# A change to a kernel

A Trainium2 kernel in raw Bass. Each change is traced through the code before it is run; then its result is given, and at the end why.

## The reference

~~~python
import numpy as np
import jax
import jax.numpy as jnp
def _softmax(x, axis=-1):
    return jax.nn.softmax(x, axis=axis)
def _gelu(x):
    return jax.nn.gelu(x, approximate=True)
def _silu(x):
    return jax.nn.silu(x)
def _sigmoid(x):
    return jax.nn.sigmoid(x)
def _layernorm(x, axis=-1, eps=1e-05):
    m = jnp.mean(x, axis=axis, keepdims=True)
    v = jnp.var(x, axis=axis, keepdims=True)
    return (x - m) / jnp.sqrt(v + eps)
def _scatter_add(tgt, idx, src, axis=0):
    return tgt.at[idx].add(src)
def _segment_sum(src, seg, n):
    return jax.ops.segment_sum(src, seg, n)
kernel_name = 'mk_adj_preln_d1_adj_r2_eeea70'
def setup_inputs(seed: int=0):
    np.random.seed(seed)
    _w = jnp.asarray
    def _rec_inputs():
        import jax
        import jax.numpy as jnp
        _gk = jax.random.key(seed)
        x = -0.0005207 + 1.001 * jax.random.normal(jax.random.fold_in(_gk, 1), (4096, 128), jnp.float32)
        _a = jax.random.bernoulli(jax.random.fold_in(_gk, 2), 0.00195312, (4096, 4096))
        adj = _a.astype(jnp.int32)
        return (x, adj)
    x, adj = _rec_inputs()
    def _L0_gnn_setup():
        import jax, jax.numpy as jnp
        import numpy as np
        ALPHA = 0.2
        MASK_VAL = -9000000000000000.0
        key = jax.random.key(seed)
        k1, k2, k3, k4 = jax.random.split(key, 4)
        N, Fin, Fout = (4096, 128, 128)
        h = jax.random.normal(k1, (N, Fin), dtype=jnp.float32)
        adj = jax.random.randint(k2, (N, N), 0, 2, dtype=jnp.int32)
        W = jax.random.normal(k3, (Fin, Fout), dtype=jnp.float32) * 0.06
        a = jax.random.normal(k4, (2 * Fout, 1), dtype=jnp.float32) * 0.06
        return {'h': h, 'adj': adj, 'W': W, 'a': a}
    _L0_gnn_all = _L0_gnn_setup()
    _L0_gnn_in = {k: v for k, v in _L0_gnn_all.items() if k in ('W', 'a')}
    del _L0_gnn_all
    return {'x': x, 'adj': adj, 'L0_gnn_W': _L0_gnn_in['W'], 'L0_gnn_a': _L0_gnn_in['a']}
def reference(x, adj, L0_gnn_W, L0_gnn_a):
    import jax
    import jax.numpy as jnp
    def _L0_gnn_ref(h, adj, W, a):
        import jax, jax.numpy as jnp
        import numpy as np
        ALPHA = 0.2
        MASK_VAL = -9000000000000000.0
        Fout = W.shape[1]
        Wh = h @ W
        a1, a2 = (a[:Fout, 0], a[Fout:, 0])
        e = (Wh @ a1)[:, None] + (Wh @ a2)[None, :]
        e = jnp.where(e > 0, e, ALPHA * e)
        e = jnp.where(adj > 0, e, MASK_VAL)
        attention = jax.nn.softmax(e, axis=1)
        h_prime = attention @ Wh
        return jax.nn.elu(h_prime)
    h = jnp.maximum(_layernorm(x, axis=-1), 0.0)
    x = x + _L0_gnn_ref(h, adj, L0_gnn_W, L0_gnn_a)
    return x
_drawn_inputs = setup_inputs
def setup_inputs(seed=0):
    import zlib
    import numpy as np
    out = dict(_drawn_inputs(seed))
    spreads = {}
    factors = {}
    for name, (base, spread) in spreads.items():
        noise = np.random.default_rng([zlib.crc32(name.encode()), seed]).standard_normal(out[name].shape)
        drawn = base * np.exp(spread * noise) if base else spread * noise
        out[name] = jnp.asarray(drawn.astype(out[name].dtype))
    for name, factor in factors.items():
        out[name] = (out[name] * factor).astype(out[name].dtype)
    return out
~~~

## The kernel

This version passes the check below. Parts that the changes do not touch are left out, as marked.

~~~python
from contextlib import ExitStack
import math
import concourse.bass as bass
from concourse import mybir
ALU = mybir.AluOpType
ACT = mybir.ActivationFunctionType
AX = mybir.AxisListType
F32 = mybir.dt.float32
F16 = mybir.dt.float16
BF16 = mybir.dt.bfloat16
I32 = mybir.dt.int32
U32 = mybir.dt.uint32
U8 = mybir.dt.uint8
P = 128
BT = 4
BLOCK = BT * P
CT = 2 * BT
CHUNK = CT * P
EPS = 1e-5
ALPHA = 0.2
B = 1.0 - ALPHA
LOG_WEIGHT = 7.5 * math.log(2.0)
LOG_VALUE = 10.0 * math.log(2.0)
SEED = 2.0 ** -50
WEIGHT_RANGE = (0.6, 60000.0)
VALUE_SQUARES = 60000.0 ** 2
VALUE_RMS = 4.0
MASKED = 9e15
RING = 4
WORDS = 4
PT = 3
def bass_graph_attention(nc: bass.Bass, x: bass.AP, adj: bass.AP, w: bass.AP, a: bass.AP, out: bass.AP):
    N, F = x.shape
    T = N // P
    NB = N // BLOCK
    G = NB // 2
    C = N // CHUNK
    U = NB
    V = F + 1
    W2 = F + 2
    VP = 160
    LO, HI = 0, 1
    BANKS = ((0, 3), (3, 6), (6, 8))
    assert F == P and w.shape == (F, F) and N == 4096
    x_v = x.rearrange("(b p q) f -> b p q f", p=P, q=BT)
    out_v = out.rearrange("(c b p q) f -> c p b q f", b=2, p=P, q=BT)
    adj_v = adj.rearrange("(c b p q) (u j) -> c b u p q j", b=2, p=P, q=BT, j=BLOCK)
    adj_rows_v = adj.rearrange("(b p q) j -> b p q j", p=P, q=BT)
    out_rows_v = out.rearrange("(b p q) f -> b p q f", p=P, q=BT)
    with ExitStack() as ctx:
        def sb(name, shape, dt):
            return ctx.enter_context(nc.sbuf_tensor(name, shape, dt))
        def ps(name, shape, dt):
            return ctx.enter_context(nc.psum_tensor(name, shape, dt))
        def sem(name):
            return ctx.enter_context(nc.semaphore(name))
        x_sb = sb("x_sb", [P, T, F], F32)
        raw = sb("raw", [P, RING, CT, BLOCK], I32)
        mask = sb("mask", [P, RING, CT, BLOCK], U8)
        words = sb("words", [P, WORDS, CHUNK], F32)
        g_row = sb("g_row", [P, N], F32)
        val = sb("val", [P, T, 2, VP], F16)
        wh_sb = sb("wh_sb", [P, T, W2], F32)
        h_t = sb("h_t", [P, 4, BLOCK], F32)
        hn = sb("hn", [P, 2, BT, F], F32)
        v32 = sb("v32", [P, 2, CT, F], F32)
        num = sb("num", [P, CT, V], F32)
        hp = sb("hp", [P, CT, F], F32)
# ... lines 69 to 74 left out
        ident_b = sb("ident_b", [P, P], BF16)
# ... lines 76 to 88 left out
        gq_word = sb("gq_word", [P, 2, T], F32)
# ... lines 90 to 98 left out
        general = sb("general", [1, 1], I32)
        slot = [raw[:, s].rearrange("p t j -> p (t j)") for s in range(RING)]
        adj_rows = slot[1]
        score = slot[2].bitcast(F32)
        keep = slot[3].bitcast(F32)
        weights_t = keep.rearrange("p (t i) -> p t i", i=P)
        f2_row = g_row[:]
        row_max = sb("row_max", [P, 2], F32)
        row_sum = sb("row_sum", [P, 2], F32)
        x_tile, res_tile, hp_tile, pos_tile, neg_tile = hn[:, 0, 0], hn[:, 0, 1], hn[:, 0, 2], hn[:, 0, 3], hn[:, 1, 0]
        acc = ps("acc", [P, 4, 512], F32)
        mask_t = ps("mask_t", [P, 2, 2, 512], F32)
        aux = acc[:, 3, :]
        words_h = words[:].bitcast(F16).rearrange("p s (i e) -> p s i e", e=2)
        gq_word_h = gq_word[:].bitcast(F16).rearrange("p u (t e) -> p u t e", e=2)
        mask_pairs = mask[:].bitcast(BF16).rearrange("p s t (j h) -> p s t j h", h=2)
        maskt_pairs = mask_t[:].bitcast(BF16)
        maskt_bytes = mask_t[:].bitcast(U8).rearrange("p s h (i e) -> p s h i e", e=2)
        def acc_tile(t):
            return acc[:, t // PT, (t % PT) * V:(t % PT + 1) * V]
        def acc_bank(k):
            t0, t1 = BANKS[k]
            return acc[:, k, 0:(t1 - t0) * V].rearrange("p (t v) -> p t v", v=V)
        def projected(bank, n):
            return bank[:, 0:n * W2].rearrange("p (t f) -> p t f", f=W2)
        def group(g):
            return slice(g * CT, (g + 1) * CT)
        def turned_bank(b):
            return mask_t[:, 1, b % 2, :]
        x_in = [sem(f"x_in{b}") for b in range(NB)]
        w_in = sem("w_in")
        raw_in = [[sem(f"raw_in{s}_{k}") for k in range(2)] for s in range(RING)]
        first_bytes = sem("first_bytes")
        act_bytes = sem("act_bytes")
        turned = sem("turned")
        words_ready = sem("words_ready")
        words_free = sem("words_free")
        acc_done = sem("acc_done")
        acc_free = sem("acc_free")
        ident_ready = sem("ident_ready")
        consts = sem("consts")
        warm_ready = sem("warm_ready")
        dve_chain = sem("dve_chain")
        mean_in = sem("mean_in")
        var_ready = sem("var_ready")
# ... lines 144 to 180 left out
        out_done = sem("out_done")
# ... lines 182 to 192 left out
        gen_exp = sem("gen_exp")
        gen_turned = sem("gen_turned")
        gen_copied = sem("gen_copied")
        gen_prod = sem("gen_prod")
        gen_neg = sem("gen_neg")
        gen_elu = sem("gen_elu")
        gen_res = sem("gen_res")
        gen_out = sem("gen_out")
        GEN_STEPS = 10
        OUT_DMAS = C - 1 + 4
        block = ctx.enter_context(nc.Block())
        def wait_bank(engine, c, k):
            if k < 2:
                engine.wait_ge(acc_done, 2 * c + k + 1)
            else:
                engine.wait_ge(words_free, U * BT * (c + 1))
        @block.sync
        def _(sp):
            def load_x(b):
                sp.dma_start(x_sb[:, b * BT:(b + 1) * BT, :], x_v[b]).then_inc(x_in[b], 16)
            def load_raw(n, k):
                sp.dma_start(raw[:, n % RING, k * BT:(k + 1) * BT], adj_v[n // U, k, n % U]).then_inc(raw_in[n % RING][k], 16)
            for b in range(4):
                load_x(b)
            load_raw(0, 0)
            for b in range(4, 6):
                load_x(b)
            load_raw(0, 1)
            for b in range(6, NB):
                load_x(b)
            for n in range(1, C * U):
                for k in range(2):
                    if n == RING and k == 0:
                        sp.wait_ge(first_bytes, 1)
                    elif n >= RING:
                        sp.wait_ge(act_bytes, 2 * (n - RING) + k)
                    load_raw(n, k)
            last = x_sb[:, (C - 1) * CT:C * CT]
            sp.wait_ge(last_res, 1)
            sp.dma_start(out_v[C - 1, :, 0, 0:3], last[:, 0:3]).then_inc(out_done, 16)
            sp.wait_ge(last_res, 2)
            sp.dma_start(out_v[C - 1, :, 0, 3:4], last[:, 3:4]).then_inc(out_done, 16)
            sp.dma_start(out_v[C - 1, :, 1, 0:2], last[:, 4:6]).then_inc(out_done, 16)
            sp.wait_ge(last_res, 3)
            sp.dma_start(out_v[C - 1, :, 1, 2:4], last[:, 6:8]).then_inc(out_done, 16)
            sp.wait_ge(general_ready, 1)
            with sp.If(sp.value_load(general[0:1, 0:1], min_val=0, max_val=1) > 0):
                sp.wait_ge(out_done, 16 * OUT_DMAS)
                with sp.Fori(0, NB) as b:
                    with sp.Fori(0, BT) as q:
                        sp.wait_ge(gen_res, b * BT + q + 1)
                        sp.nop(nofuse=True)
                        sp.dma_start(adj_rows, adj_rows_v[bass.ds(b, 1), :, bass.ds(q, 1)].rearrange("g p q j -> (g p q) j")
                                     ).then_inc(gen_in, 16)
                        sp.dma_start(x_tile, x_v[bass.ds(b, 1), :, bass.ds(q, 1)].rearrange("g p q f -> (g p q) f")
                                     ).then_inc(gen_in, 16)
                        sp.wait_ge(gen_res, b * BT + q + 2)
                        sp.nop(nofuse=True)
                        sp.dma_start(out_rows_v[bass.ds(b, 1), :, bass.ds(q, 1)].rearrange("g p q f -> (g p q) f"), res_tile
                                     ).then_inc(gen_out, 16)
                        sp.wait_ge(gen_out, (b * BT + q + 1) * 16)
                        sp.nop(nofuse=True)
            sp.wait_ge(out_done, 16 * OUT_DMAS)
        @block.gpsimd
        def _(pool):
            nc.gpsimd.memset(ident[:], 0.0).then_inc(ident_ready, 1)
            pool.wait_ge(ident_ready, 1)
            nc.gpsimd.affine_select(out=ident[:], in_=ident[:], compare_op=ALU.not_equal, fill=1.0, base=0,
                                    pattern=[[-1, P]], channel_multiplier=1).then_inc(ident_ready, 1)
            pool.wait_ge(ident_ready, 2)
            nc.gpsimd.tensor_copy(ident_b[:], ident[:]).then_inc(ident_ready, 1)
            nc.gpsimd.memset(ones[:], 1.0)
            nc.gpsimd.memset(seed_row[:], SEED).then_inc(consts, 1)
            pool.sem_inc(hp_ready, 1)
            def inverse_deviation(i, t0, t1):
                pool.wait_ge(var_ready, i + 1)
                nc.gpsimd.tensor_tensor(half_rstd[:, t0:t1], var4[:, t0:t1], minus_half[:, 0:t1 - t0], ALU.pow).then_inc(rstd_ready, 1)
            def centre(b):
                pool.wait_ge(mean_in, b // 2 + 2)
                pool.wait_ge(ht_ps, b - 1)
                for q in range(2, BT):
                    t = b * BT + q
                    last = nc.gpsimd.tensor_scalar(hn[:, b % 2, q], x_sb[:, t], -2.0, twice[:, t:t + 1], ALU.mult, ALU.add)
                last.then_inc(hn_pool, 1)
            def weigh(g):
                pool.wait_ge(z_ready, 2)
                if g == 2:
                    pool.wait_ge(vl_first, 2)
                if g == 3:
                    pool.wait_ge(vl_ready, 1)
                nc.gpsimd.tensor_tensor(v32[:, g % 2], wh_sb[:, group(g), 0:F],
                                        dv[:, group(g)].unsqueeze(2).broadcast_to([P, CT, F]), ALU.mult).then_inc(v32_ready, 1)
                pool.wait_ge(vh_ready, g + 2)
                nc.gpsimd.tensor_tensor(val[:, group(g), 1, 0:F], v32[:, g % 2], val[:, group(g), 0, 0:F], ALU.subtract
                                        ).then_inc(vl_ready, 1)
# ... lines 288 to 296 left out
            total = v32[:, 0]
            nc.gpsimd.tensor_tensor(total, wh_sb[:, group(0), 0:F], wh_sb[:, group(1), 0:F], ALU.add).then_inc(wh_sum, 1)
            for g in range(2, G):
                pool.wait_ge(wh_sum, g - 1)
                nc.gpsimd.tensor_tensor(total, total, wh_sb[:, group(g), 0:F], ALU.add).then_inc(wh_sum, 1)
            for i, n in enumerate((4, 2, 1)):
                pool.wait_ge(wh_sum, G - 1 + i)
                nc.gpsimd.tensor_tensor(total[:, 0:n], total[:, 0:n], total[:, n:2 * n], ALU.add).then_inc(wh_sum, 1)
            def tail(c):
                pool.wait_ge(rz_ready, c + 1)
                nc.gpsimd.tensor_tensor(hp[:], num[:, :, 0:F], rz[:].unsqueeze(2).broadcast_to([P, CT, F]), ALU.mult
                                        ).then_inc(hp_ready, 1)
                pool.wait_ge(hp_ready, c + 2)
                pool.nop(nofuse=True)
                nc.gpsimd.tensor_scalar(neg[:], hp[:], 0.0, None, ALU.min).then_inc(neg_ready, 1)
                pool.wait_ge(pos_ready, c + 1)
                nc.gpsimd.tensor_tensor(hp[:], hp[:], x_sb[:, group(c)], ALU.add).then_inc(sum_ready, 1)
                pool.wait_ge(res_ready, c + 1)
            pool.wait_ge(squares_ready, G)
            for c in range(C - 1):
                tail(c)
            nc.gpsimd.tensor_scalar(hp[:], x_sb[:, (C - 1) * CT:C * CT], -1.0, None, ALU.add).then_inc(less_one, 1)
            pool.drain().then_inc(pool_done, 1)
        @block.scalar
        def _(act):
# ... lines 322 to 325 left out
            def centre(b):
                act.wait_ge(mean_in, b + 1 if b < 2 else b // 2 + 2)
                if b >= 2:
                    act.wait_ge(ht_ps, b - 1)
                for q in range(2) if b >= 2 else range(2, BT):
                    t = b * BT + q
                    last = nc.scalar.activation(hn[:, b % 2, q], x_sb[:, t], ACT.Identity, scale=-2.0, bias=twice[:, t:t + 1])
                last.then_inc(hn_act, 1)
            def rectify(b):
                act.wait_ge(ht_ps, b + 1)
                if b >= 4:
                    act.wait_ge(wh_ps, 3 * (b // 2 - 2) + 3)
                nc.scalar.activation(h_t[:, b % 4], turned_bank(b), ACT.Relu, scale=-1.0).then_inc(ht_ready, 1)
            def exponentials(g0, g1):
                act.wait_ge(wh_ready, 3 * g1)
                tt = slice(g0 * CT, g1 * CT)
                f1, f2 = (wh_sb[:, tt, F + u] for u in range(2))
                for row, f, scale, bias in ((gq[:, 0, tt], f1, -B, log_weight), (gq[:, 1, tt], f2, B, log_weight),
                                            (dv[:, tt], f2, ALPHA, log_value)):
                    nc.scalar.activation(row, f, ACT.Exp, scale=scale, bias=bias[:, 0:1]).then_inc(exps_ready, 1)
            def high_values(g, t0, t1):
                if g == 0:
                    act.wait_ge(v32_first, t1 // BT)
                else:
                    act.wait_ge(v32_ready, g)
                nc.scalar.copy(val[:, g * CT + t0:g * CT + t1, 0, 0:F], v32[:, g % 2, t0:t1]).then_inc(vh_ready, 1)
            def to_bytes(c, u, k):
                n = c * U + u
                act.wait_ge(raw_in[u % RING][k], (2 * c + u // RING + 1) * 16)
                if n >= RING:
                    act.wait_ge(turned, n - RING + 1)
                nc.scalar.activation(mask[:, u % RING, k * BT:(k + 1) * BT], raw[:, u % RING, k * BT:(k + 1) * BT], ACT.Sigmoid,
                                     scale=64.0, bias=step_bias[:, 0:1]).then_inc(act_bytes, 1)
            def row_copy(g, k):
                act.wait_ge(spread_ps, 2 * g + k + 1)
                nc.scalar.copy(g_row[:, g * CHUNK + k * 512:g * CHUNK + (k + 1) * 512], mask_t[:, 0, k, :] if g == 0 else aux
                               ).then_inc(grow_ready, 1)
            def square(g):
                if g >= 1:
                    act.wait_ge(squares_ready, g)
                nc.scalar.activation(neg[:], val[:, group(g), 0, 0:F], ACT.Square, accum_out=squares[:, g:g + 1]
                                     ).then_inc(squares_ready, 1)
            centre(0)
# ... lines 369 to 408 left out
            act.wait_ge(vh_ready, 2 + G - 1)
            for g in range(G):
                square(g)
            def tail(c):
                act.wait_ge(neg_ready, c + 1)
                nc.scalar.activation(hp[:], hp[:], ACT.Relu).then_inc(pos_ready, 1)
                nc.scalar.activation(neg[:], neg[:], ACT.Exp).then_inc(ex_ready, 1)
            def store(c):
                act.wait_ge(res_ready, c + 1)
                act.dma_start(out_v[c].rearrange("p b q f -> p b (q f)"),
                              x_sb[:, group(c)].rearrange("p (b q) f -> p b (q f)", b=2)).then_inc(out_done, 16)
            for c in range(1, C):
                for u in range(6):
                    for k in range(2):
                        to_bytes(c, u, k)
                tail(c - 1)
                for u in range(6, U):
                    for k in range(2):
                        to_bytes(c, u, k)
                store(c - 1)
            nc.scalar.activation(warm[:], warm[:], ACT.Exp).then_inc(warm_ready, 1)
            act.drain().then_inc(act_done, 1)
            for k, (t0, t1) in enumerate(BANKS):
                act.wait_ge(last_rz, k + 1)
                if k < len(BANKS) - 1:
                    for t in range(t0, t1):
                        last = nc.scalar.activation(pos[:, t], num[:, t, 0:F], ACT.Relu, scale=rz[:, t:t + 1])
                    last.then_inc(last_pos, 1)
                for t in range(t0, t1):
                    last = nc.scalar.activation(neg[:, t], num[:, t, 0:F], ACT.Exp, scale=rz[:, t:t + 1])
                last.then_inc(last_ex, 1)
            act.wait_ge(general_ready, 1)
            with act.If(act.value_load(general[0:1, 0:1], min_val=0, max_val=1) > 0):
                act.sem_inc(gen_row, 1)
                with act.Fori(0, T) as t:
                    act.wait_ge(gen_spread, t + 1)
                    nc.scalar.copy(f2_row[:, bass.ds(t * P, P)], acc[:, 1, 0:P]).then_inc(gen_row, 1)
                with act.Fori(0, T) as t:
                    act.wait_ge(gen_max, t + 1)
                    nc.scalar.activation(score, score, ACT.Exp, bias=row_max[:, 1:2], accum_out=row_sum[:, 0:1]
# ... lines 449 to 452 left out
        def _(dve):
            links = [0]
            def link(ins):
                links[0] += 1
                ins.then_inc(dve_chain, 1)
                dve.wait_ge(dve_chain, links[0])
# ... lines 459 to 463 left out
            def row_halves(b):
                dve.wait_ge(x_in[b], 16)
                for t in range(b * BT, (b + 1) * BT):
                    last = nc.vector.bn_stats(stats[:, t, :], x_sb[:, t, :])
                return last
            def moments(i, t0, t1):
                tt = slice(t0, t1)
                nc.vector.tensor_tensor(twice[:, tt], stats[:, tt, 1], stats[:, tt, 4], ALU.add).then_inc(mean_in, 1)
                link(nc.vector.tensor_tensor(apart[:, tt], stats[:, tt, 1], stats[:, tt, 4], ALU.subtract))
                nc.vector.scalar_tensor_tensor(spread_sq[:, tt], stats[:, tt, 2], F * EPS, stats[:, tt, 5], ALU.add, ALU.add)
                link(nc.vector.tensor_tensor(apart[:, tt], apart[:, tt], apart[:, tt], ALU.mult))
                nc.vector.scalar_tensor_tensor(var4[:, tt], spread_sq[:, tt], 4.0 / F, apart[:, tt], ALU.mult, ALU.add
                                               ).then_inc(var_ready, 1)
            def centre(b):
                dve.wait_ge(mean_in, b + 1)
                for q in range(2):
                    t = b * BT + q
                    last = nc.vector.tensor_scalar(hn[:, b % 2, q], x_sb[:, t], -2.0, twice[:, t:t + 1], ALU.mult, ALU.add)
                last.then_inc(hn_dve, 1)
            def keep_projected(g, k):
                t0, t1 = BANKS[k]
                tt = slice(g * CT + t0, g * CT + t1)
                dve.wait_ge(wh_ps, 3 * g + k + 1)
                dve.wait_ge(rstd_ready, g + 2 if g else 1 + (t1 > BT))
                nc.vector.tensor_tensor(wh_sb[:, tt], projected(acc[:, k, :], t1 - t0),
                                        half_rstd[:, tt].unsqueeze(2).broadcast_to([P, t1 - t0, W2]), ALU.mult).then_inc(wh_ready, 1)
            def make_words(g0, g1, exps):
                tt = slice(g0 * CT, g1 * CT)
                dve.wait_ge(exps_ready, exps - 1)
                link(nc.vector.tensor_scalar(gq_hi[:, :, tt].bitcast(U32), gq[:, :, tt].bitcast(U32), 0xFFFFE000, None,
                                             ALU.bitwise_and))
                nc.vector.tensor_copy(gq_word_h[:, :, tt, HI], gq_hi[:, :, tt]).then_inc(word_ready, 1)
                nc.vector.tensor_tensor(gq_word_h[:, :, tt, LO], gq[:, :, tt], gq_hi[:, :, tt], ALU.subtract).then_inc(word_ready, 1)
            def split_weights_sums(g0, g1, exps):
                tt = slice(g0 * CT, g1 * CT)
                dve.wait_ge(exps_ready, exps)
                link(nc.vector.tensor_copy(val[:, tt, 0, F], dv[:, tt]))
                nc.vector.tensor_tensor(val[:, tt, 1, F], dv[:, tt], val[:, tt, 0, F], ALU.subtract).then_inc(z_ready, 1)
            def first_values(k):
                tt = slice(k * BT, (k + 1) * BT)
                dve.wait_ge(exps_ready, 3)
                nc.vector.tensor_tensor(v32[:, 0, tt], wh_sb[:, tt, 0:F], dv[:, tt].unsqueeze(2).broadcast_to([P, BT, F]), ALU.mult
                                        ).then_inc(v32_first, 1)
            def first_low_values(k):
                tt = slice(k * BT, (k + 1) * BT)
                dve.wait_ge(vh_ready, k + 1)
                nc.vector.tensor_tensor(val[:, tt, 1, 0:F], v32[:, 0, tt], val[:, tt, 0, 0:F], ALU.subtract).then_inc(vl_first, 1)
            def weights(c, u, q):
                n = c * U + u
                if q % 2 == 0:
                    if q == 0:
                        dve.wait_ge(turned, n + 1)
                if n >= 1:
                    dve.wait_ge(words_free, 4 * n + q - WORDS + 1)
                t = u * BT + q
                nc.vector.scalar_tensor_tensor(words[:, q], g_row[:, c * CHUNK:(c + 1) * CHUNK], gq_word[:, 1, t:t + 1],
                                               maskt_bytes[:, u % 2, q // 2, :, q % 2], ALU.max, ALU.mult).then_inc(words_ready, 1)
            def take_sums(c):
                dve.wait_ge(hp_ready, c + 1)
                for k, (t0, t1) in enumerate(BANKS):
                    wait_bank(dve, c, k)
                    nc.vector.tensor_tensor(num[:, t0:t1], acc_bank(k), seed_row[:].unsqueeze(1).broadcast_to([P, t1 - t0, V]), ALU.add
                                            ).then_inc(acc_free, 1)
                dve.wait_ge(acc_free, 3 * c + 3)
                nc.vector.reciprocal(rz[:], num[:, :, F]).then_inc(rz_ready, 1)
            def result(c):
                dve.wait_ge(ex_ready, c + 1)
                dve.wait_ge(sum_ready, c + 1)
                nc.vector.scalar_tensor_tensor(x_sb[:, group(c)], neg[:], -1.0, hp[:], ALU.add, ALU.add
                                               ).then_inc(res_ready, 1)
            for b in range(2):
                link(row_halves(b))
                moments(b, b * BT, (b + 1) * BT)
                centre(b)
            row_halves(2)
            link(row_halves(3))
            moments(2, CT, 2 * CT)
            for k in range(3):
                keep_projected(0, k)
            dve.wait_ge(raw_in[0][0], 16)
            nc.vector.tensor_scalar(mask[:, 0, 0:BT], raw[:, 0, 0:BT], 0, None, ALU.is_gt).then_inc(first_bytes, 1)
            make_words(0, 1, 3)
            first_values(0)
            split_weights_sums(0, 1, 3)
            row_halves(4)
            link(row_halves(5))
            moments(3, 2 * CT, 3 * CT)
            first_low_values(0)
            first_values(1)
# ... lines 553 to 567 left out
            for u in range(1, U):
                for q in range(BT):
# ... lines 570 to 573 left out
                    if (u, q) == (7, 2):
                        dve.wait_ge(mean_ps, 1)
                        dve.wait_ge(consts, 6)
                        nc.vector.tensor_scalar(seed_row[:, 0:F], aux[:, 0:F], SEED / N, None, ALU.mult).then_inc(mean_ready, 1)
                    weights(0, u, q)
            dve.wait_ge(mean_ready, 1)
# ... lines 580 to 589 left out
            W = 2 * T
# ... lines 591 to 597 left out
            def last_result(k):
                t0, t1 = BANKS[k]
                dve.wait_ge(last_ex, k + 1)
                nc.vector.scalar_tensor_tensor(x_sb[:, last + t0:last + t1], neg[:, t0:t1], 1.0, hp[:, t0:t1], ALU.min, ALU.add
                                               ).then_inc(last_res, 1)
# ... lines 603 to 618 left out
            dve.wait_ge(check_ps, 1)
            nc.vector.tensor_scalar(outside[:, 0:1], aux[0:1, 0:1], P * (W + G) - 0.5, None, ALU.is_lt)
            link(nc.vector.tensor_scalar(outside[:, 1:2], aux[0:1, 1:2], N * F * VALUE_RMS ** 2, None, ALU.is_lt))
            link(nc.vector.tensor_tensor(general[:], outside[:, 0:1], outside[:, 1:2], ALU.max))
            dve.wait_ge(act_done, 1)
            dve.wait_ge(pool_done, 1)
            dve.drain().then_inc(general_ready, 1)
            with dve.If(dve.value_load(general[0:1, 0:1], min_val=0, max_val=1) > 0):
                dve.sem_inc(gen_copied, 1)
                dve.sem_inc(gen_res, 1)
                dve.wait_ge(gen_row, T + 1)
                with dve.Fori(0, T) as t:
                    step = [0]
                    def then(ins):
                        step[0] += 1
                        ins.then_inc(gen_step, 1)
                        dve.wait_ge(gen_step, t * GEN_STEPS + step[0])
                    dve.wait_ge(gen_in, (t + 1) * 32)
                    nc.vector.tensor_scalar(keep.rearrange("p (b q j) -> p b q j", b=NB, q=BT),
                                            adj_rows.rearrange("p (b j q) -> p b q j", b=NB, q=BT), 0, None, ALU.is_gt)
                    then(nc.vector.tensor_scalar(score, f2_row, wh_sb[:, bass.ds(t, 1), F:F + 1].rearrange("p t f -> p (t f)"), None,
                                                 ALU.add))
                    then(nc.vector.scalar_tensor_tensor(score, score, ALPHA, score, ALU.mult, ALU.max))
                    then(nc.vector.tensor_tensor(score, score, keep, ALU.mult))
                    then(nc.vector.tensor_scalar(keep, keep, MASKED, -MASKED, ALU.mult, ALU.add))
                    then(nc.vector.tensor_tensor(score, score, keep, ALU.add))
                    then(nc.vector.tensor_reduce(row_max[:, 0:1], score, AX.X, ALU.max))
                    nc.vector.tensor_scalar(row_max[:, 1:2], row_max[:, 0:1], -1.0, None, ALU.mult).then_inc(gen_max, 1)
                    for half in range(2):
                        dve.wait_ge(gen_turned, 2 * t + half + 1)
                        nc.vector.tensor_copy(keep[:, half * N // 2:(half + 1) * N // 2].rearrange("p (b j) -> p b j", j=512),
                                              acc[:]).then_inc(gen_copied, 1)
                    dve.wait_ge(gen_exp, t + 1)
                    then(nc.vector.reciprocal(row_sum[:, 1:2], row_sum[:, 0:1]))
                    dve.wait_ge(gen_prod, t + 1)
                    then(nc.vector.tensor_scalar(hp_tile, mask_t[:, 1, 1, 0:F], row_sum[:, 1:2], None, ALU.mult))
                    nc.vector.tensor_scalar(neg_tile, hp_tile, 0.0, None, ALU.min).then_inc(gen_neg, 1)
                    then(nc.vector.tensor_scalar(pos_tile, hp_tile, 0.0, None, ALU.max))
                    then(nc.vector.tensor_tensor(pos_tile, pos_tile, x_tile, ALU.add))
                    dve.wait_ge(gen_elu, t + 1)
                    assert step[0] == GEN_STEPS
                    nc.vector.scalar_tensor_tensor(res_tile, neg_tile, -1.0, pos_tile, ALU.add, ALU.add).then_inc(gen_res, 1)
        @block.tensor
        def _(pe):
            pe.wait_ge(ident_ready, 3)
            pe.wait_ge(consts, 6)
            def turn_x(b):
                pe.wait_ge(hn_act, b + 1)
                if b < 2:
                    pe.wait_ge(hn_dve, b + 1)
                else:
                    pe.wait_ge(hn_pool, b - 1)
                    pe.wait_ge(ht_ready, b - 1)
                for q in range(BT):
                    last = nc.tensor.transpose(turned_bank(b)[:, q * P:(q + 1) * P], hn[:, b % 2, q], ident[:])
                last.then_inc(ht_ps, 1)
            def project(g, k):
                t0, t1 = BANKS[k]
                pe.wait_ge(ht_ready, 2 * g + 1 + (t1 > BT))
                if g >= 1:
                    pe.wait_ge(wh_ready, 3 * (g - 1) + k + 1)
                bank = projected(acc[:, k, :], PT)
                for t in range(t0, t1):
                    last = nc.tensor.matmul(bank[:, t - t0], h_t[:, (2 * g + t // BT) % 4, (t % BT) * P:(t % BT + 1) * P], w_sb[:],
                                            start=True, stop=True)
                last.then_inc(wh_ps, 1)
            def spread_words(g, k):
                pe.wait_ge(word_ready, 4 if g else 2)
                bank = mask_t[:, 0, k, :] if g == 0 else aux
                for q in range(BT):
                    t = g * CT + k * BT + q
                    last = nc.tensor.transpose(bank[:, q * P:(q + 1) * P], gq_word[:, 0, t:t + 1].broadcast_to([P, P]), ident[:])
                last.then_inc(spread_ps, 1)
            def turn(c, u):
                n = c * U + u
                pe.wait_ge(act_bytes, 2 * n + 1)
                if n >= 2:
                    pe.wait_ge(words_ready, 4 * (n - 1))
                for h in range(2):
                    for t in range(CT):
                        last = nc.tensor.transpose(maskt_pairs[:, u % 2, h, t * P:(t + 1) * P], mask_pairs[:, u % RING, t, :, h], ident_b[:])
                last.then_inc(turned, 1)
            def product(c, u, q):
                n = c * U + u
                first = (u, q) == (0, 0)
                pe.wait_ge(words_ready, 4 * n + q + 1)
                tile = u * BT + q
                for t in range(CT):
                    if first and t % PT == 0:
                        if c == 0:
                            pe.wait_ge(wh_ready, 3 * (G - 1) + t // PT + 1)
                        else:
                            pe.wait_ge(acc_free, 3 * (c - 1) + t // PT + 1)
                    high = words_h[:, q, t * P:(t + 1) * P, HI]
                    low = words_h[:, q, t * P:(t + 1) * P, LO]
                    nc.tensor.matmul(acc_tile(t), high, val[:, tile, 0, 0:V], start=first and t % PT == 0, stop=False, skip_group_check=True)
                    nc.tensor.matmul(acc_tile(t), high, val[:, tile, 1, 0:V], start=False, stop=False, skip_group_check=True)
                    last = nc.tensor.matmul(acc_tile(t), low, val[:, tile, 0, 0:V], start=False, stop=False, skip_group_check=True)
                    if (u, q) == (U - 1, BT - 1) and t in (2, 5):
                        last.then_inc(acc_done, 1)
                last.then_inc(words_free, 1)
            def last_product():
                pe.wait_ge(words_ready, N // P * C)
                for t in range(CT):
                    for q in range(BT):
                        tile = (U - 1) * BT + q
                        high = words_h[:, q, t * P:(t + 1) * P, HI]
                        low = words_h[:, q, t * P:(t + 1) * P, LO]
                        nc.tensor.matmul(acc_tile(t), high, val[:, tile, 0, 0:V], start=False, stop=False, skip_group_check=True)
                        nc.tensor.matmul(acc_tile(t), high, val[:, tile, 1, 0:V], start=False, stop=False, skip_group_check=True)
                        last = nc.tensor.matmul(acc_tile(t), low, val[:, tile, 0, 0:V], start=False, stop=False, skip_group_check=True)
                    if t in (2, 5, 7):
                        last.then_inc(acc_done, 1)
            def keep_awake(n):
                for _ in range(n):
                    nc.tensor.matmul(mask_t[:, 0, 0, :], ident_b[:], ident_b[:].unsqueeze(1).broadcast_to([P, BT, P]), start=True, stop=True)
# ... lines 735 to 737 left out
            nc.tensor.transpose(aux[:, 0:F], w_sb[:, 0:F], ident[:])
            nc.tensor.transpose(aux[:, F:W2], a_sb[:], ident[0:2, 0:2]).then_inc(wt_ps, 1)
            keep_awake(2)
            pe.wait_ge(wt_ready, 1)
            nc.tensor.matmul(aux[:, F:W2], wa_t[:, 0:F], wa_t[:, F:W2], start=True, stop=True).then_inc(wa_ps, 1)
            turn_x(1)
            pe.wait_ge(wa_ready, 1)
# ... lines 745 to 765 left out
            for u in range(U):
# ... lines 767 to 774 left out
                for q in range(BT):
                    product(0, u, q)
                    if q == 1:
                        if u == 0:
                            pe.wait_ge(ht_ready, NB)
                        turn(0, u + 1)
                    if u in (2, 3, 4) and q % 2 == 0:
                        i = 2 * (u - 2) + q // 2
                        if i >= 1:
                            pe.wait_ge(grow_ready, 2 + i)
                        spread_words(1 + i // 2, i % 2)
                    if (u, q) == (6, 3):
                        pe.wait_ge(grow_ready, 2 * G)
                        pe.wait_ge(wh_sum, G + 2)
                        nc.tensor.matmul(aux[:, 0:F], ones[:].broadcast_to([P, P]), v32[:, 0, 0], start=True, stop=True
                                         ).then_inc(mean_ps, 1)
            for c in range(1, C):
                for u in range(U):
                    if (c, u) == (C - 1, U - 1):
                        last_product()
                    else:
                        turn(c, u + 1)
                        for q in range(BT):
                            product(c, u, q)
            pe.wait_ge(check_ready, 1)
            pe.wait_ge(mean_ready, 1)
            nc.tensor.matmul(aux[0:1, 0:2], ones[:], check[:], start=True, stop=True).then_inc(check_ps, 1)
            pe.wait_ge(general_ready, 1)
            with pe.If(pe.value_load(general[0:1, 0:1], min_val=0, max_val=1) > 0):
                for t in range(T):
                    pe.wait_ge(gen_row, t + 1)
                    nc.tensor.transpose(acc[:, 1, 0:P], wh_sb[:, t, F + 1:W2].broadcast_to([P, P]), ident[:]).then_inc(gen_spread, 1)
                pe.wait_ge(gen_row, T + 1)
                with pe.Fori(0, T) as t:
                    pe.wait_ge(gen_exp, t + 1)
                    for half in range(2):
                        pe.wait_ge(gen_copied, 2 * t + half + 1)
                        for i in range(T // 2):
                            j = half * T // 2 + i
                            last = nc.tensor.transpose(acc[:, i // 4, (i % 4) * P:(i % 4 + 1) * P], score[:, j * P:(j + 1) * P], ident[:])
                        last.then_inc(gen_turned, 1)
                    pe.wait_ge(gen_copied, 2 * t + 3)
                    pe.wait_ge(gen_res, t + 1)
                    for j in range(T):
                        last = nc.tensor.matmul(mask_t[:, 1, 1, 0:F], weights_t[:, j], wh_sb[:, j, 0:F], start=(j == 0), stop=(j == T - 1))
                    last.then_inc(gen_prod, 1)
_INS = ['x', 'adj', 'L0_gnn_W', 'L0_gnn_a']
_OUTS = [((4096, 128), 'float32')]
def kernel(**inputs):
# ... lines 824 to 829 left out
    for name in _INS:
        a = _np.ascontiguousarray(inputs[name])
        arrays[f"in_{name}_dram"] = a
        args.append(nc.dram_tensor(f"in_{name}_dram", a.shape, _mybir.dt.from_np(a.dtype), kind="ExternalInput").ap())
    for i, (shape, dtype) in enumerate(_OUTS):
        dt = _mybir.dt.from_np(_np.dtype(dtype))
        args.append(nc.dram_tensor(f"out_{i}_dram", shape, dt, kind="ExternalOutput").ap())
# ... lines 837 to 841 left out
~~~

## The check

Each version is built for the chip and then run in the instruction-level simulator with its race detector on. The run must end, and the outputs must be finite and agree with the reference within bounds. A version can fail by a data race, a semaphore race, a deadlock, NaN or inf, wrong values, a read of memory that it has not written, or a refusal by the build. The simulator fills memory that was never written with NaN and refuses most reads of bytes that still belong to an earlier tile.

## Change 1, to the kernel above

~~~diff
--- before.py
+++ after.py
@@ -36,17 +36,19 @@
     G = NB // 2
     C = N // CHUNK
     U = NB
+    BESIDE = (C - 1) * U
     V = F + 1
     W2 = F + 2
     VP = 160
     LO, HI = 0, 1
     BANKS = ((0, 3), (3, 6), (6, 8))
     assert F == P and w.shape == (F, F) and N == 4096
-    x_v = x.rearrange("(b p q) f -> b p q f", p=P, q=BT)
-    out_v = out.rearrange("(c b p q) f -> c p b q f", b=2, p=P, q=BT)
-    adj_v = adj.rearrange("(c b p q) (u j) -> c b u p q j", b=2, p=P, q=BT, j=BLOCK)
-    adj_rows_v = adj.rearrange("(b p q) j -> b p q j", p=P, q=BT)
-    out_rows_v = out.rearrange("(b p q) f -> b p q f", p=P, q=BT)
+    x_v = x.rearrange("(b g p e) f -> b p g (e f)", g=2, p=P, e=2)
+    out_v = out.rearrange("(c d p e) f -> c p d (e f)", d=4, p=P, e=2)
+    adj_v = adj.rearrange("(c d p e) (u j) -> c d u p e j", d=4, p=P, e=2, j=BLOCK)
+    x_rows_v = x.rearrange("(d p e) f -> d p e f", p=P, e=2)
+    adj_rows_v = adj.rearrange("(d p e) j -> d p e j", p=P, e=2)
+    out_rows_v = out.rearrange("(d p e) f -> d p e f", p=P, e=2)
     with ExitStack() as ctx:
         def sb(name, shape, dt):
             return ctx.enter_context(nc.sbuf_tensor(name, shape, dt))
@@ -111,9 +113,12 @@
         aux = acc[:, 3, :]
         words_h = words[:].bitcast(F16).rearrange("p s (i e) -> p s i e", e=2)
         gq_word_h = gq_word[:].bitcast(F16).rearrange("p u (t e) -> p u t e", e=2)
-        mask_pairs = mask[:].bitcast(BF16).rearrange("p s t (j h) -> p s t j h", h=2)
+        mask_pairs = mask[:].bitcast(BF16).rearrange("p s t (h j) -> p s t h j", h=2)
         maskt_pairs = mask_t[:].bitcast(BF16)
         maskt_bytes = mask_t[:].bitcast(U8).rearrange("p s h (i e) -> p s h i e", e=2)
+        beside_bufs = [h_t[:, 0:2], h_t[:, 2:4], v32[:, 0], v32[:, 1]] + [raw[:, s, 0:2] for s in range(RING)]
+        beside_pairs = [s.rearrange("p a b -> p (a b)").bitcast(BF16).rearrange("p (m i) -> p m i", i=P) for s in beside_bufs]
+        beside_bytes = [s.rearrange("p a b -> p (a b)").bitcast(U8).rearrange("p (t h i e) -> p t h i e", h=2, i=P, e=2) for s in beside_bufs]
         def acc_tile(t):
             return acc[:, t // PT, (t % PT) * V:(t % PT + 1) * V]
         def acc_bank(k):
@@ -131,6 +136,7 @@
         first_bytes = sem("first_bytes")
         act_bytes = sem("act_bytes")
         turned = sem("turned")
+        beside = [sem(f"beside{u}") for u in range(U)]
         words_ready = sem("words_ready")
         words_free = sem("words_free")
         acc_done = sem("acc_done")
@@ -199,7 +205,7 @@
         gen_res = sem("gen_res")
         gen_out = sem("gen_out")
         GEN_STEPS = 10
-        OUT_DMAS = C - 1 + 4
+        OUT_DMAS = C - 1 + 3
         block = ctx.enter_context(nc.Block())
         def wait_bank(engine, c, k):
             if k < 2:
@@ -209,9 +215,10 @@
         @block.sync
         def _(sp):
             def load_x(b):
-                sp.dma_start(x_sb[:, b * BT:(b + 1) * BT, :], x_v[b]).then_inc(x_in[b], 16)
+                sp.dma_start(x_sb[:, b * BT:(b + 1) * BT, :].rearrange("p (g e) f -> p g (e f)", e=2), x_v[b]).then_inc(x_in[b], 16)
             def load_raw(n, k):
-                sp.dma_start(raw[:, n % RING, k * BT:(k + 1) * BT], adj_v[n // U, k, n % U]).then_inc(raw_in[n % RING][k], 16)
+                for d in (2 * k, 2 * k + 1):
+                    sp.dma_start(raw[:, n % RING, 2 * d:2 * d + 2], adj_v[n // U, d, n % U]).then_inc(raw_in[n % RING][k], 16)
             for b in range(4):
                 load_x(b)
             load_raw(0, 0)
@@ -227,30 +234,31 @@
                     elif n >= RING:
                         sp.wait_ge(act_bytes, 2 * (n - RING) + k)
                     load_raw(n, k)
-            last = x_sb[:, (C - 1) * CT:C * CT]
+            def store_last(d0, d1):
+                sp.dma_start(out_v[C - 1, :, d0:d1], x_sb[:, (C - 1) * CT + 2 * d0:(C - 1) * CT + 2 * d1].rearrange("p (d e) f -> p d (e f)", e=2)
+                             ).then_inc(out_done, 16)
             sp.wait_ge(last_res, 1)
-            sp.dma_start(out_v[C - 1, :, 0, 0:3], last[:, 0:3]).then_inc(out_done, 16)
+            store_last(0, 1)
             sp.wait_ge(last_res, 2)
-            sp.dma_start(out_v[C - 1, :, 0, 3:4], last[:, 3:4]).then_inc(out_done, 16)
-            sp.dma_start(out_v[C - 1, :, 1, 0:2], last[:, 4:6]).then_inc(out_done, 16)
+            store_last(1, 3)
             sp.wait_ge(last_res, 3)
-            sp.dma_start(out_v[C - 1, :, 1, 2:4], last[:, 6:8]).then_inc(out_done, 16)
+            store_last(3, 4)
             sp.wait_ge(general_ready, 1)
             with sp.If(sp.value_load(general[0:1, 0:1], min_val=0, max_val=1) > 0):
                 sp.wait_ge(out_done, 16 * OUT_DMAS)
-                with sp.Fori(0, NB) as b:
-                    with sp.Fori(0, BT) as q:
-                        sp.wait_ge(gen_res, b * BT + q + 1)
+                with sp.Fori(0, T // 2) as d:
+                    with sp.Fori(0, 2) as e:
+                        sp.wait_ge(gen_res, d * 2 + e + 1)
                         sp.nop(nofuse=True)
-                        sp.dma_start(adj_rows, adj_rows_v[bass.ds(b, 1), :, bass.ds(q, 1)].rearrange("g p q j -> (g p q) j")
+                        sp.dma_start(adj_rows, adj_rows_v[bass.ds(d, 1), :, bass.ds(e, 1)].rearrange("g p e j -> (g p e) j")
                                      ).then_inc(gen_in, 16)
-                        sp.dma_start(x_tile, x_v[bass.ds(b, 1), :, bass.ds(q, 1)].rearrange("g p q f -> (g p q) f")
+                        sp.dma_start(x_tile, x_rows_v[bass.ds(d, 1), :, bass.ds(e, 1)].rearrange("g p e f -> (g p e) f")
                                      ).then_inc(gen_in, 16)
-                        sp.wait_ge(gen_res, b * BT + q + 2)
+                        sp.wait_ge(gen_res, d * 2 + e + 2)
                         sp.nop(nofuse=True)
-                        sp.dma_start(out_rows_v[bass.ds(b, 1), :, bass.ds(q, 1)].rearrange("g p q f -> (g p q) f"), res_tile
+                        sp.dma_start(out_rows_v[bass.ds(d, 1), :, bass.ds(e, 1)].rearrange("g p e f -> (g p e) f"), res_tile
                                      ).then_inc(gen_out, 16)
-                        sp.wait_ge(gen_out, (b * BT + q + 1) * 16)
+                        sp.wait_ge(gen_out, (d * 2 + e + 1) * 16)
                         sp.nop(nofuse=True)
             sp.wait_ge(out_done, 16 * OUT_DMAS)
         @block.gpsimd
@@ -351,11 +359,18 @@
                 nc.scalar.copy(val[:, g * CT + t0:g * CT + t1, 0, 0:F], v32[:, g % 2, t0:t1]).then_inc(vh_ready, 1)
             def to_bytes(c, u, k):
                 n = c * U + u
-                act.wait_ge(raw_in[u % RING][k], (2 * c + u // RING + 1) * 16)
-                if n >= RING:
+                act.wait_ge(raw_in[u % RING][k], (2 * c + u // RING + 1) * 32)
+                if n >= BESIDE + RING:
+                    act.wait_ge(beside[u - RING], 16)
+                elif n >= RING:
                     act.wait_ge(turned, n - RING + 1)
                 nc.scalar.activation(mask[:, u % RING, k * BT:(k + 1) * BT], raw[:, u % RING, k * BT:(k + 1) * BT], ACT.Sigmoid,
                                      scale=64.0, bias=step_bias[:, 0:1]).then_inc(act_bytes, 1)
+            def turn_beside(u):
+                act.wait_ge(act_bytes, 2 * (BESIDE + u) + 1)
+                act.wait_ge(words_ready, BT * (BESIDE - U))
+                act.dma_start(beside_pairs[u], mask_pairs[:, u % RING].rearrange("p t h j -> p (t h j)"), transpose=True
+                              ).then_inc(beside[u], 16)
             def row_copy(g, k):
                 act.wait_ge(spread_ps, 2 * g + k + 1)
                 nc.scalar.copy(g_row[:, g * CHUNK + k * 512:g * CHUNK + (k + 1) * 512], mask_t[:, 0, k, :] if g == 0 else aux
@@ -415,16 +430,19 @@
                 nc.scalar.activation(neg[:], neg[:], ACT.Exp).then_inc(ex_ready, 1)
             def store(c):
                 act.wait_ge(res_ready, c + 1)
-                act.dma_start(out_v[c].rearrange("p b q f -> p b (q f)"),
-                              x_sb[:, group(c)].rearrange("p (b q) f -> p b (q f)", b=2)).then_inc(out_done, 16)
+                act.dma_start(out_v[c], x_sb[:, group(c)].rearrange("p (d e) f -> p d (e f)", e=2)).then_inc(out_done, 16)
             for c in range(1, C):
                 for u in range(6):
                     for k in range(2):
                         to_bytes(c, u, k)
+                    if c == C - 1:
+                        turn_beside(u)
                 tail(c - 1)
                 for u in range(6, U):
                     for k in range(2):
                         to_bytes(c, u, k)
+                    if c == C - 1:
+                        turn_beside(u)
                 store(c - 1)
             nc.scalar.activation(warm[:], warm[:], ACT.Exp).then_inc(warm_ready, 1)
             act.drain().then_inc(act_done, 1)
@@ -511,13 +529,20 @@
             def weights(c, u, q):
                 n = c * U + u
                 if q % 2 == 0:
-                    if q == 0:
+                    if q == 0 and n < BESIDE:
                         dve.wait_ge(turned, n + 1)
                 if n >= 1:
                     dve.wait_ge(words_free, 4 * n + q - WORDS + 1)
                 t = u * BT + q
-                nc.vector.scalar_tensor_tensor(words[:, q], g_row[:, c * CHUNK:(c + 1) * CHUNK], gq_word[:, 1, t:t + 1],
-                                               maskt_bytes[:, u % 2, q // 2, :, q % 2], ALU.max, ALU.mult).then_inc(words_ready, 1)
+                word, row = words[:, q], g_row[:, c * CHUNK:(c + 1) * CHUNK]
+                if n < BESIDE:
+                    turned_bytes = maskt_bytes[:, u % 2, q // 2, :, q % 2]
+                else:
+                    if q == 0:
+                        dve.wait_ge(beside[u], 16)
+                    turned_bytes = beside_bytes[u][:, :, q // 2, :, q % 2]
+                    word, row = (v.rearrange("p (t i) -> p t i", i=P) for v in (word, row))
+                nc.vector.scalar_tensor_tensor(word, row, gq_word[:, 1, t:t + 1], turned_bytes, ALU.max, ALU.mult).then_inc(words_ready, 1)
             def take_sums(c):
                 dve.wait_ge(hp_ready, c + 1)
                 for k, (t0, t1) in enumerate(BANKS):
@@ -540,7 +565,7 @@
             moments(2, CT, 2 * CT)
             for k in range(3):
                 keep_projected(0, k)
-            dve.wait_ge(raw_in[0][0], 16)
+            dve.wait_ge(raw_in[0][0], 32)
             nc.vector.tensor_scalar(mask[:, 0, 0:BT], raw[:, 0, 0:BT], 0, None, ALU.is_gt).then_inc(first_bytes, 1)
             make_words(0, 1, 3)
             first_values(0)
@@ -634,8 +659,8 @@
                         ins.then_inc(gen_step, 1)
                         dve.wait_ge(gen_step, t * GEN_STEPS + step[0])
                     dve.wait_ge(gen_in, (t + 1) * 32)
-                    nc.vector.tensor_scalar(keep.rearrange("p (b q j) -> p b q j", b=NB, q=BT),
-                                            adj_rows.rearrange("p (b j q) -> p b q j", b=NB, q=BT), 0, None, ALU.is_gt)
+                    nc.vector.tensor_scalar(keep.rearrange("p (d e j) -> p d e j", j=P, e=2),
+                                            adj_rows.rearrange("p (d j e) -> p d e j", j=P, e=2), 0, None, ALU.is_gt)
                     then(nc.vector.tensor_scalar(score, f2_row, wh_sb[:, bass.ds(t, 1), F:F + 1].rearrange("p t f -> p (t f)"), None,
                                                  ALU.add))
                     then(nc.vector.scalar_tensor_tensor(score, score, ALPHA, score, ALU.mult, ALU.max))
@@ -696,7 +721,7 @@
                     pe.wait_ge(words_ready, 4 * (n - 1))
                 for h in range(2):
                     for t in range(CT):
-                        last = nc.tensor.transpose(maskt_pairs[:, u % 2, h, t * P:(t + 1) * P], mask_pairs[:, u % RING, t, :, h], ident_b[:])
+                        last = nc.tensor.transpose(maskt_pairs[:, u % 2, h, t * P:(t + 1) * P], mask_pairs[:, u % RING, t, h], ident_b[:])
                 last.then_inc(turned, 1)
             def product(c, u, q):
                 n = c * U + u
@@ -793,7 +818,8 @@
                     if (c, u) == (C - 1, U - 1):
                         last_product()
                     else:
-                        turn(c, u + 1)
+                        if c * U + u + 1 < BESIDE:
+                            turn(c, u + 1)
                         for q in range(BT):
                             product(c, u, q)
             pe.wait_ge(check_ready, 1)
~~~

### Trace

1. The diff in order.
 - `BESIDE = 24`; the x, out and adj views go from `(b p q)` to `(d p e)` row order; new `x_rows_v`.
 - `mask_pairs` becomes `(h j)`; new views `beside_bufs/pairs/bytes` over `h_t`, `v32` and `raw[:, s, 0:2]`.
 - Eight semaphores `beside[u]`; `OUT_DMAS` goes 7 to 6.
 - SP: `load_x`, `load_raw` (two DMAs per half), `store_last`, general loop.
 - ACT: `to_bytes` waits, new `turn_beside`, `store`.
 - DVE: `weights` source for n >= 24, wait value 32, general-path permutation.
 - PE: `turn` index, and no turn for n >= 24.

2. Row order of x. Row = 512b+256g+2p+e lands in tile 4b+2g+e, partition p. `(e f)` merges in DRAM (strides F and 1) and in `x_sb`, so both sides are [128, 2, 256]. First b=0 gives tiles 0..3, last b=7 gives 28..31. `out_v` is row = 1024c+256d+2p+e, tile 8c+2d+e. The two agree.

3. adj rows and columns. `adj_v[n//U, d, n%U]` is [p, e, j] and goes to raw tiles 2d, 2d+1, so half k covers 4k..4k+3. Column j=256g+2i+e within block u: byte pair j//2=128g+i, and `(h j)` gives h=g. `weights` takes `q//2` as h and `q%2` as e; tile u*4+q has g=q//2, e=q%2. The PE-turned form matches `val` and `gq_word` tile order.

4. Does `raw_in` still count exactly? Each half now adds 32. `to_bytes` waits `(2c + u//4 + 1)*32`, which is 32(n//4+1): n=0 gives 32, n=13 (c=1,u=5) gives 128, n=31 gives 256. The DVE wait is 32. The Trainium skill's DMA page warns that DMAs in flight on one semaphore can mix; here the wait asks for both in full, and the next load on that semaphore waits for `first_bytes` or `act_bytes >= 2(n-4)+k`, which follows the consumer's wait. No other increments can fill it.

5. Final stores. BANKS end at 3, 6, 8. `last_res` 1: tiles 0..2 ready, `store_last(0,1)` reads 0,1. `last_res` 2: 0..5 ready, reads 2..5. `last_res` 3: reads 6,7. Three DMAs plus three from `store` equals 6. Exact.

6. Operands of the transposing DMA. Source: mask slot, 8*512 bytes = 2048 bf16, shape [128, 2048]. Destination: [128, 16, 128] bf16, 4096 bytes; `h_t[:, 0:2]` is 2*512*4=4096, `v32[:, 0]` is 8*128*4=4096, `raw[:, s, 0:2]` is 2*512*4=4096. It is issued from ACT, is 2-byte, has 128 partitions and targets SBUF, as the Trainium skill's DMA page demands. All eight come from one stream, and no other printed DMA transposes. Element: out[p, m, i] = in[i, 128m+p] with m=2t+h, byte address 512t+256h+2i+e, the same split `(t h i e)` in `beside_bytes`. The skill does not say how the builder treats a three-dimensional destination; block-wise transposition is the natural reading, a residual risk.

7. Is the mask complete before the DMA reads it? `act_bytes` starts with (0,0,1), since DVE makes (0,0,0), so (n,k) ends at 2n+k. `turn_beside(u)` waits 2(24+u)+1: u=0 gives 49, u=7 gives 63, both halves in. Overwrite of the slot: n=24..27 wait `turned` 21..24. PE now turns n=0..23, so `turned` ends at exactly 24, and n=27's demand of 24 is met. n=28..31 wait `beside[0..3] >= 16`, the read of the same slot. Closed.

8. Are the destinations free? `words_ready >= 64` means n=0..15 weighed.
 - `h_t`: last read by `project(3, k)`; DVE waits `wh_ps` in `keep_projected` before word 64. Free.
 - `v32[:, 0]`: `wh_sum` 6, then the mean matmul, whose `mean_ps` DVE awaits before weights(0,7,2). Free.
 - `v32[:, 1]`: read by ACT copies (ACT waits `vh_ready` 5) and by Pool's group 3 subtraction, issued before the sums whose `wh_sum` reaches 6. Is Pool issue order enough? The Trainium skill says Pool cores do not wait for each other between instructions. Group 3 low values feed PE products for u=6,7, so `vl_ready` must be awaited in the omitted lines 767 to 774; word 60 to 63 imply those products ended. Not printed, but the passing code needs it.
 - `raw[:, s, 0:2]`, used by u=4+s: n=28+s is the last load of slot s, and step 7's wait proves ACT has read both halves. No load follows. Free.

9. DVE side. `if q == 0: dve.wait_ge(beside[u], 16)` precedes all four reads. The operands `word`, `row`, `turned_bytes` are all [128, 8, 128], SBUF, starting at partition 0, with an fp32 [P,1] scalar; u8 stride 2 is legal at any byte address. Flat word index 128t+i equals the old order. `words_free` and `words_ready` counts do not change: last 4*31+3-4+1=124 awaited, and `last_product` awaits 128.

10. Removed turns on PE. For (2,7) the turn of n=24 is dropped; product still waits `words_ready`. Does any bank use rely on it? `mask_t` is then unread until the general path, whose PE ops follow `general_ready`. `product` guards `acc` with `acc_free` as before.

11. Can it block? ACT at c=3 u=0 waits 64 words; DVE reaches n=15 with bytes made in c=0,1 and with tail(0), already issued in c=1. At u=4 ACT waits its own DMA of u=0. tail(2) comes after u=5; DVE's sums for c=2 need words up to n=23 and PE, and any words of n=24 put before them need `beside[0]`, issued ahead of tail(2), and `words_free` up to 96, which the products through n=23 reach. SP loads of n=28 need `act_bytes` 48, free of DVE. No cycle.

12. General path. Keep is `(d e j)` from `(d j e)`, 16*2*128, matching tile 2d+e. SP runs 16*2=32 steps with `gen_res` d*2+e+1. `score` and `keep` cover beside buffers 6 and 7, whose only reader is DVE, and their DMAs were awaited. `adj_rows` over slot 1 is written after `gen_res`, incremented past `general_ready`. Ordered.

13. Hidden names: `pos` and `neg` are declared in left-out lines. `pos` is written only after `last_rz`, after the last beside read; an alias of `neg` cannot be excluded, nor is it shown.

14. Forecast: nothing printed breaks. The riskiest access is the transposing DMA into `h_t` and `v32` while earlier users might linger; it is closed by `act.wait_ge(words_ready, BT * (BESIDE - U))`, with reuse of the mask slot closed by `act.wait_ge(beside[u - RING], 16)`. Remaining risk: a builder rule on the transpose shape, then a race through unseen lines. A pass is expected.

Verdict before the run: it passes the check (chance of passing: 80 in 100).

### Result

The version passed the check. It also gave the right result on a Trainium2 chip.

## Why change 1 passed

A near version deadlocked:

~~~text
DeadlockException: Deadlock detected!
simulate(): machine quiescent with 46 timeline(s) still parked — deadlock:
  core 0 I-1257: parked on SemWait { wait: SyncWait { sync_type: semaphore, id: 124, ant_name: Some("beside4"), wait_mode: sem_ge_imm, wait_value: Some(16), wait_reg: None }, receive_overhead_ns: 7 }
  core 0 I-245: parked on SemWait { wait: SyncWait { sync_type: semaphore, id: 174, ant_name: Some("last_res"), wait_mode: sem_ge_imm, wait_value: Some(1), wait_reg: None }, receive_overhead_ns: 0 }
[cut]
~~~

From that version to this one:

~~~diff
--- before.py
+++ after.py
@@ -361,8 +361,8 @@
                 n = c * U + u
                 act.wait_ge(raw_in[u % RING][k], (2 * c + u // RING + 1) * 32)
-                if n >= RING:
-                    act.wait_ge(turned, n - RING + 1)
                 if n >= BESIDE + RING:
                     act.wait_ge(beside[u - RING], 16)
+                elif n >= RING:
+                    act.wait_ge(turned, n - RING + 1)
                 nc.scalar.activation(mask[:, u % RING, k * BT:(k + 1) * BT], raw[:, u % RING, k * BT:(k + 1) * BT], ACT.Sigmoid,
                                      scale=64.0, bias=step_bias[:, 0:1]).then_inc(act_bytes, 1)
~~~

The easiest place to break was reuse of a mask slot by the last four column blocks. The condition `if c * U + u + 1 < BESIDE:` leaves PE turning only n = 0 to 23, so `turned` ends at 24 (the turn of n = 0 is in left-out lines). `to_bytes` for n = 24 to 27 asks for 21 to 24 and is met. For n = 28 to 31 the mask slot is released by the transposing DMA instead, and `act.wait_ge(beside[u - RING], 16)` waits for `beside[0]` to `beside[3]`.

The near version kept `if n >= RING: act.wait_ge(turned, n - RING + 1)` for those blocks as well. At n = 28 it asks for 25, which no increment supplies. ACT stops before `turn_beside(4)`, so `beside4` is never raised. The message shows a wait parked on `beside4` at 16 (likely DVE in `weights(3, 4, 0)`) and one on `last_res` at 1, which is SP before the first of its three last stores. The printed part does not show ACT's own wait; that link follows from the code.

The deciding rule comes from the code: a wait must not exceed the total its increments reach. The `elif` keeps it.

The trace in hindsight. Step 7 decided it: `turned` ends at 24, n = 27 asks for 24, and later blocks wait on `beside`.

Step 11 is false in "need `act_bytes` 48, free of DVE": 48 includes the first half of n = 24, which waits `turned` 21, and the turn of n = 20 waits `words_ready` 76, written by DVE. There is still no cycle.

Step 10 is false in "`mask_t` is then unread": after the dropped turn, DVE's four weights of n = 23 may still read it. PE writes nothing there, so it is harmless.

Step 8 guessed at a `vl_ready` wait in left-out lines, and step 13 left an alias of `neg` open. The pass settles the build's acceptance of the three-dimensional destination in step 6; the chip run gave right results with it.

To carry over. When a change moves the last iterations of a producer to another engine or DMA, recount the old semaphore's final total and check every remaining wait, including slot-reuse waits several iterations later, against it.
